# A change to a kernel

A Trainium2 kernel in Tile for eight cores. Each change is traced through the code before it is run; then its result is given, and at the end why.

## The inputs

From the reference program:

~~~python
kernel_name = 'mk_seq_postln_d1_jaxref_r4_7d7797'
~~~

The reference program's inputs, by name, type and shape, before any split over the cores:

~~~text
L0_attn_x: bfloat16 [4, 1024, 256]
L0_attn_w_qkv: bfloat16 [768, 256]
L0_attn_b_qkv: bfloat16 [768]
L0_attn_w_out: bfloat16 [256, 256]
L0_attn_b_out: bfloat16 [256]
L0_ffn_router_w: bfloat16 [256, 64]
L0_ffn_router_b: bfloat16 [64]
L0_ffn_w1: bfloat16 [64, 256, 64]
L0_ffn_b1: bfloat16 [64, 64]
L0_ffn_w2: bfloat16 [64, 64, 256]
L0_ffn_b2: bfloat16 [64, 256]
L0_ffn_sw1: bfloat16 [2, 256, 512]
L0_ffn_sb1: bfloat16 [2, 512]
L0_ffn_sw2: bfloat16 [2, 512, 256]
L0_ffn_sb2: bfloat16 [2, 256]
~~~

## The kernel

This version passes the check below.

~~~python
import concourse.bass as bass
from concourse import mybir
F32 = mybir.dt.float32
BF16 = mybir.dt.bfloat16
F16 = mybir.dt.float16
AF = mybir.ActivationFunctionType
ALU = mybir.AluOpType
AX = mybir.AxisListType.X
ENG = mybir.EngineType
P = 128
def input_shard_spec():
    return {"L0_attn_x": (("core_a", "core_b"), None, None)}
def kernel(tc, ins, outs):
    nc = tc.nc
    out = outs[0]
    x = ins["L0_attn_x"][:, :, :].rearrange("o s d -> (o s) d")
    with (
        tc.sbuf_pool(name="const", bufs=1) as cp,
        tc.sbuf_pool(name="work", bufs=3) as wp,
        tc.psum_pool(name="pss", bufs=3) as pss,
        tc.psum_pool(name="pso", bufs=2) as pso,
        tc.manual_schedule(engines={ENG.Activation, ENG.PE, ENG.SP, ENG.Pool}),
    ):
        ident = cp.tile([P, P], BF16, name="ident")
        warm = cp.tile([P, 512], BF16, name="warm")
        nc.vector.memset(warm[:], 0.0)
        nc.vector.memset(ident[:], 1.0)
        nc.gpsimd.affine_select(
            out=ident[:], in_=ident[:], compare_op=ALU.is_equal, fill=0.0, base=0, pattern=[[-1, P]], channel_multiplier=1
        )
        brqk = cp.tile([36, 4, 32], BF16, name="brqk")
        nc.vector.memset(brqk[:], 0.0)
        nc.vector.memset(brqk[0:4, :, 16:17], 1.0)
        wTp = cp.tile([P, 2, 2, 16, 32], BF16, name="wTp")
        nc.vector.memset(wTp[:, :, :, :, 16:32], 0.0)
        hv = nc.vector.partition_id() % 2
        idf = cp.tile([P, P], F16, name="idf")
        ngp = cp.tile([P, 4, 4, 4, 32], F16, name="ngp")
        va = cp.tile([P, 8, 16, 17], F16, name="va")
        mhalf = cp.tile([P, 2], F32, name="mhalf")
        xse = cp.tile([P, 2, 8, 17], F32, name="xse")
        cwT = cp.tile([66, 512], BF16, name="cwT")
        xs = cp.tile([P, 8, 256], BF16, name="xs")
        xres0 = cp.tile([P, 256], BF16, name="xres0")
        xa = x.rearrange("(a r) d -> r a d", a=2)
        wqkv = cp.tile([P, 6, 256], BF16, name="wqkv")
        wo = cp.tile([P, 2, 256], BF16, name="wo")
        brow = cp.tile([40, P], BF16, name="brow")
        bvc = cp.tile([P, 2, 1], BF16, name="bvc")
        bo_bc = cp.tile([P, 256], BF16, name="bo_bc")
        rw = cp.tile([P, 2, 64], BF16, name="rw")
        rb_bc = cp.tile([P, 64], BF16, name="rb_bc")
        w1s = cp.tile([P, 2, 64, 64], BF16, name="w1s")
        w2s = cp.tile([P, 32, 256], BF16, name="w2s")
        sw1s = cp.tile([P, 2, 2, 512], BF16, name="sw1s")
        sw2s = cp.tile([P, 2, 4, 256], BF16, name="sw2s")
        b2s = cp.tile([66, 256], BF16, name="b2s")
        scr = cp.tile([P, 1], BF16, name="scr")
        bqkv = ins["L0_attn_b_qkv"]
        nc.scalar.activation(scr[:], warm[:, 0:1], AF.Exp)
        nc.scalar.dma_start(out=wqkv[:], in_=ins["L0_attn_w_qkv"][:, :].rearrange("(t p) d -> p t d", p=P))
        nc.sync.dma_start(out=xs[:, 0:2, :], in_=xa[0:P, :, :])
        h = nc.sync.partition_id() % 2
        nc.sync.dma_start(
            out=xs[:, 2:5, :], in_=x[bass.ds(128 + h * 512, 384), :].rearrange("(t p) d -> p t d", p=P)
        )
        nc.sync.dma_start(
            out=xs[:, 5:8, :], in_=x[bass.ds(640 - h * 512, 384), :].rearrange("(t p) d -> p t d", p=P)
        )
        nc.gpsimd.dma_start(out=brqk[0:4, :, 0:16], in_=bqkv[256:512].rearrange("(u j d) -> u j d", j=4, d=16))
        nc.gpsimd.dma_start(out=brqk[32:36, :, 0:16], in_=bqkv[0:256].rearrange("(u j d) -> u j d", j=4, d=16))
        nc.gpsimd.tensor_copy(idf[:], ident[:])
        nc.gpsimd.memset(ngp[:].rearrange("p u t j c -> p (u t j c)"), 0.0)
        nc.gpsimd.memset(va[:, :, :, 16:17], 1.0)
        nc.gpsimd.memset(mhalf[:], -0.5)
        nc.gpsimd.memset(xse[64:128, :, :, :], 0.0)
        nc.gpsimd.memset(cwT[64:66, :], 1.0)
        nc.sync.dma_start(out=wo[:], in_=ins["L0_attn_w_out"][:, :].rearrange("(t p) d -> p t d", p=P))
        nc.sync.dma_start(out=bvc[:], in_=bqkv[512:768].rearrange("(k p o) -> p k o", p=P, o=1))
        nc.sync.dma_start(out=bo_bc[:], in_=ins["L0_attn_b_out"][:].partition_broadcast(P))
        for a in range(2):
            nc.sync.dma_start(out=xres0[a * 64 : a * 64 + 64, :], in_=xa[bass.ds(h * 64, 64), a, :])
        nc.sync.dma_start(out=rw[:], in_=ins["L0_ffn_router_w"][:, :].rearrange("(p k) e -> p k e", k=2))
        nc.sync.dma_start(out=rb_bc[:], in_=ins["L0_ffn_router_b"][:].partition_broadcast(P))
        nc.sync.dma_start(out=brow[0:32, :], in_=ins["L0_ffn_b1"][:, :].rearrange("(m e) h -> m (e h)", e=2))
        nc.sync.dma_start(out=brow[32:40, :], in_=ins["L0_ffn_sb1"][:, :].rearrange("s (c p) -> (s c) p", p=P))
        nc.sync.dma_start(out=sw1s[:], in_=ins["L0_ffn_sw1"][:, :, :].rearrange("s (p k) h -> p s k h", k=2))
        nc.sync.dma_start(out=sw2s[:], in_=ins["L0_ffn_sw2"][:, :, :].rearrange("s (c p) d -> p s c d", p=P))
        nc.sync.dma_start(out=b2s[0:64, :], in_=ins["L0_ffn_b2"][:, :])
        nc.sync.dma_start(out=b2s[64:66, :], in_=ins["L0_ffn_sb2"][:, :])
        w1v = ins["L0_ffn_w1"][:, :, :].rearrange("e (p k) h -> p k e h", k=2)
        w2v = ins["L0_ffn_w2"][:, :, :].rearrange("e h d -> (e h) d").rearrange("(m p) d -> p m d", p=P)
        for i in range(4):
            for k in range(2):
                nc.sync.dma_start(out=w1s[:, k, i * 16 : i * 16 + 16, :], in_=w1v[:, k, i * 16 : i * 16 + 16, :])
            nc.sync.dma_start(out=w2s[:, i * 8 : i * 8 + 8, :], in_=w2v[:, i * 8 : i * 8 + 8, :])
        wTv = cp.tile([P, 2, 256], BF16, name="wTv")
        woT = cp.tile([P, 2, 256], BF16, name="woT")
        xT = cp.tile([P, 2, 1024], BF16, name="xT")
        xTo = cp.tile([P, 2, P], BF16, name="xTo")
        bcol = cp.tile([P, 40], F32, name="bcol")
        bqk = cp.tile([P, 8], F32, name="bqk")
        pw = pso.tile([P, 512], F32, name="pw", tag="o")
        for i in range(7):
            nc.tensor.matmul(pw[:], lhsT=warm[:, 0:P], rhs=warm[:], start=True, stop=True)
        pt = pss.tile([P, 2, 1024], BF16, name="pt", tag="s")
        for k in range(2):
            for t in range(6):
                nc.tensor.transpose(pt[:, k, t * P : t * P + P], wqkv[:, t, k * P : k * P + P], ident[:])
        def w_copy(cp_, k):
            cp_(
                wTp[:, k, :, :, 0:16].rearrange("p s a d -> p (s a) d"),
                pt[:, k, 0:512].rearrange("p (a d) -> p a d", d=16),
            )
        def x_transposes(c):
            px = pss.tile([P, 2, 1024], BF16, name="px", tag="s")
            for k in range(2):
                for t in range(4):
                    nc.tensor.transpose(
                        px[:, k, t * P : t * P + P], xs[:, c * 4 + t, k * P : k * P + P], ident[:]
                    )
            nc.scalar.copy(xT[:, 0, c * 512 : c * 512 + 512], px[:, 0, 0:512])
            nc.vector.tensor_copy(xT[:, 1, c * 512 : c * 512 + 512], px[:, 1, 0:512])
        w_copy(nc.scalar.copy, 0)
        w_copy(nc.vector.tensor_copy, 1)
        x_transposes(0)
        x_transposes(1)
        nc.vector.tensor_copy(
            xTo[:].rearrange("p k (a s r) -> p k a s r", a=2, s=1),
            xT[:, :, 0:256].rearrange("p k (a s r) -> p k a s r", a=2, s=2)[:, :, :, bass.ds(hv, 1), :],
        )
        pb_ = pso.tile([P, 1024], BF16, name="pb_", tag="o")
        nc.tensor.transpose(pb_[:, 0:36], brqk[:].rearrange("r j c -> r (j c)"), ident[0:36, 0:36])
        nc.vector.tensor_copy(bqk[:, 4:8], pb_[:, 0:4])
        nc.vector.tensor_scalar(bqk[:, 0:4], pb_[:, 32:36], 0.25, None, ALU.mult)
        qa = cp.tile([P, 4, 512], F16, name="qa")
        qb = cp.tile([P, 4, 512], F16, name="qb")
        kT = cp.tile([P, 4, 1024], F16, name="kT")
        kT8 = kT[:].rearrange("p u (t k) -> p u t k", k=P)
        def q_proj(u):
            pq = pso.tile([P, 512], F32, name="pq", tag="o")
            for k in range(2):
                lq = wTp[:, k, 0, 4 * u : 4 * u + 4, :].rearrange("p a d -> p (a d)")
                nc.tensor.matmul(
                    pq[:, 0:P], lhsT=lq, rhs=xTo[:, k, :], start=(k == 0), stop=False, skip_group_check=True
                )
                nc.tensor.matmul(
                    pq[:, P:512], lhsT=lq, rhs=xT[:, k, 256:640], start=False, stop=(k == 1), skip_group_check=True
                )
            if u < 2:
                nc.vector.tensor_scalar(qa[:, u, :], pq[:], 0.25, bqk[:, u : u + 1], ALU.mult, ALU.add)
            else:
                nc.scalar.activation(qa[:, u, :], pq[:], AF.Identity, bias=bqk[:, u : u + 1], scale=0.25)
        def k_proj(u):
            pk = pss.tile([P, 2, 512], F32, name="pk", tag="s")
            for c in range(2):
                for k in range(2):
                    nc.tensor.matmul(
                        pk[:, c, :],
                        lhsT=wTp[:, k, 1, 4 * u : 4 * u + 4, :].rearrange("p a d -> p (a d)"),
                        rhs=xT[:, k, c * 512 : c * 512 + 512],
                        start=(k == 0),
                        stop=(k == 1),
                    )
            kb = bqk[:, 4 + u : 5 + u]
            if u < 2:
                nc.scalar.activation(kT[:, u, 0:512], pk[:, 0, :], AF.Identity, bias=kb)
                nc.vector.tensor_scalar(kT[:, u, 512:1024], pk[:, 1, :], kb, None, ALU.add)
            else:
                nc.scalar.activation(kT[:, u, :], pk[:].rearrange("p c q -> p (c q)"), AF.Identity, bias=kb)
        def v_proj(c):
            pv = pss.tile([P, 4, 256], F32, name="pv", tag="s")
            for i in range(4):
                for k in range(2):
                    nc.tensor.matmul(
                        pv[:, i, :],
                        lhsT=xT[:, k, (4 * c + i) * P : (4 * c + i) * P + P],
                        rhs=wTv[:, k, :],
                        start=(k == 0),
                        stop=(k == 1),
                    )
            nc.scalar.copy(
                va[:, 4 * c : 4 * c + 4, :, :].rearrange("p t a d -> p (t a) d")[:, :, 0:16],
                pv[:].rearrange("p t (a d) -> p (t a) d", d=16),
            )
        bvr = cp.tile([P, 2, P], BF16, name="bvr")
        nc.gpsimd.tensor_copy(bvr[:], bvc[:].to_broadcast([P, 2, P]))
        bo2 = cp.tile([P, 256], F32, name="bo2")
        xr = cp.tile([P, 4, 256], F32, name="xr")
        def side_consts():
            po = pso.tile([P, 1024], BF16, name="po", tag="o")
            for t in range(2):
                for k in range(2):
                    nc.tensor.transpose(
                        po[:, k * 256 + t * P : k * 256 + t * P + P], wo[:, t, k * P : k * P + P], ident[:]
                    )
            nc.tensor.transpose(po[:, 512:552], brow[:], ident[0:40, 0:40])
            nc.scalar.copy(woT[:].rearrange("p k d -> p (k d)"), po[:, 0:512])
            nc.scalar.copy(bcol[:], po[:, 512:552])
        def side_consts2():
            pbv = pso.tile([P, 512], F32, name="pbv", tag="o")
            for k in range(2):
                nc.tensor.matmul(pbv[:, 0:256], lhsT=bvr[:, k, :], rhs=woT[:, k, :], start=(k == 0), stop=(k == 1))
            nc.vector.tensor_tensor(bo2[:], pbv[:, 0:256], bo_bc[:], ALU.add)
            nc.gpsimd.tensor_tensor(xr[:, 0, :], xres0[:], bo2[:], ALU.add)
            for t in range(1, 4):
                nc.gpsimd.tensor_tensor(xr[:, t, :], xs[:, t + 1, :], bo2[:], ALU.add)
        mB = cp.tile([P, 2, 4, 2], F32, name="mB")
        mC = cp.tile([64, 2, 2, 4], F32, name="mC")
        ob = cp.tile([P, 4, 256], F16, name="ob")
        def max_steps(c, g):
            steps = []
            def far(jj, part):
                ka = 256 + 384 * part
                ps = pss.tile([P, 2, 512], F32, name="psx", tag="s")
                for ui in range(2):
                    for j2 in range(2):
                        r = (2 * jj + j2) * 32
                        nc.tensor.matmul(
                            ps[ui * 64 : ui * 64 + 64, j2, 0:384],
                            lhsT=qa[r : r + 32, 2 * g + ui, 0:64],
                            rhs=kT[r : r + 32, 2 * g + ui, ka : ka + 384],
                            start=True,
                            stop=True,
                            tile_position=(r, ui * 64),
                        )
                nc.vector.tensor_reduce(
                    mB[:, g, 2 * jj : 2 * jj + 2, part], ps[:, :, 0:384], AX, ALU.max, negate=True
                )
            def far_end():
                nc.vector.tensor_tensor(mB[:, g, :, 0], mB[:, g, :, 0], mB[:, g, :, 1], ALU.min)
                for ui in range(2):
                    nc.vector.tensor_copy(mC[:, g, ui, :], mB[ui * 64 : ui * 64 + 64, g, :, 0])
            def near(u, jj):
                ps = pss.tile([P, 2, 2, 256], F32, name="ps1", tag="s")
                for t2 in range(2):
                    t = 2 * c + t2
                    for j2 in range(2):
                        r = (2 * jj + j2) * 32
                        nc.tensor.matmul(
                            ps[:, j2, t2, :].rearrange("p (a k) -> p a k", a=2),
                            lhsT=qa[r : r + 32, u, t * P : t * P + P],
                            rhs=kT8[r : r + 32, u, 0 : t + 2 : t + 1, :],
                            start=True,
                            stop=True,
                        )
                nc.vector.tensor_reduce(
                    ngp[:, u, 2 * c : 2 * c + 2, 2 * jj : 2 * jj + 2, 16].rearrange("p t j -> p j t"),
                    ps[:],
                    AX,
                    ALU.max,
                    negate=True,
                )
            if c == 0:
                for jj in range(2):
                    for part in range(2):
                        steps.append(lambda jj=jj, part=part: far(jj, part))
            for ui in range(2):
                for jj in range(2):
                    def st(u=2 * g + ui, jj=jj, first=(ui == 0 and jj == 0)):
                        near(u, jj)
                        if first and c == 0:
                            far_end()
                    steps.append(st)
            return steps
        def max_insert(c, g):
            if c == 0:
                nc.vector.tensor_tensor(
                    ngp[0:64, 2 * g : 2 * g + 2, 0, :, 16],
                    ngp[0:64, 2 * g : 2 * g + 2, 0, :, 16],
                    mC[:, g, :, :],
                    ALU.min,
                )
            pg = pss.tile([P, 2, 256], F32, name="pg", tag="s")
            for ui in range(2):
                u = 2 * g + ui
                nc.tensor.matmul(
                    pg[:, ui, :],
                    lhsT=idf[:],
                    rhs=qa[:, u, c * 256 : c * 256 + 256],
                    start=(ui == 0),
                    stop=False,
                    skip_group_check=True,
                )
            for ui in range(2):
                u = 2 * g + ui
                for t2 in range(2):
                    nc.tensor.matmul(
                        pg[:, ui, t2 * P : t2 * P + P],
                        lhsT=ngp[:, u, 2 * c + t2, :, :].rearrange("p j c -> p (j c)"),
                        rhs=idf[:],
                        start=False,
                        stop=True,
                        skip_group_check=True,
                    )
            nc.scalar.copy(qb[:, 2 * g : 2 * g + 2, c * 256 : c * 256 + 256], pg[:])
        def scores(pieces):
            w = sum(q1 - q0 for _, _, _, q0, q1 in pieces[0])
            ps = pss.tile([P, 2, 512], F32, name="ps2", tag="s")
            off = 0
            for i in range(len(pieces[0])):
                for j2 in range(2):
                    j, u, kt, q0, q1 = pieces[j2][i]
                    nc.tensor.matmul(
                        ps[:, j2, off : off + q1 - q0],
                        lhsT=kT[j * 32 : j * 32 + 32, u, kt * P : kt * P + P],
                        rhs=qb[j * 32 : j * 32 + 32, u, q0:q1],
                        start=True,
                        stop=True,
                    )
                off += q1 - q0
            pT = wp.tile([P, 2, 512], F16, name="pT", bufs=6)
            nc.scalar.activation(pT[:, :, 0:w], ps[:, :, 0:w], AF.Exp)
            return pT
        def attend_steps(c, g):
            st = {}
            own = [(2 * c + t2 + 1, (2 * c + t2) * P) for t2 in range(2)]
            def views():
                if "pos" not in st:
                    pos = pso.tile([P, 512], F32, name="pos", tag="o")
                    st["pos"] = pos
                    st["pov"] = pos[:, 0:272].rearrange("p (t a d) -> p t a d", t=2, a=8)
                    st["pox"] = pos[:, 272:408].rearrange("p (j d) -> p j d", j=4)
                return st["pov"], st["pox"]
            def near_s(u, jj):
                st[u, jj] = scores(
                    [
                        [(j, u, 0, c * 256, c * 256 + 256)] + [(j, u, kt, q0, q0 + P) for kt, q0 in own]
                        for j in (2 * jj, 2 * jj + 1)
                    ]
                )
            def near_v(u, jj):
                first = "pos" not in st
                pov, _ = views()
                pA = st[u, jj]
                for j2 in range(2):
                    j = 2 * jj + j2
                    for t2 in range(2):
                        for i, kt in enumerate((0, own[t2][0])):
                            nc.tensor.matmul(
                                pov[:, t2, (u % 2) * 4 + j, :],
                                lhsT=pA[:, j2, i * 256 + t2 * P : i * 256 + t2 * P + P],
                                rhs=va[:, kt, 4 * u + j, :],
                                start=first,
                                stop=False,
                                skip_group_check=True,
                            )
                            first = False
            def far_s(jj, kts):
                st["x", jj, kts] = scores(
                    [
                        [(j, 2 * g + ui, kt, 0, 64) for kt in kts for ui in range(2)]
                        for j in (2 * jj, 2 * jj + 1)
                    ]
                )
            def far_v(jj, kts):
                _, pox = views()
                pX = st["x", jj, kts]
                for j2 in range(2):
                    j = 2 * jj + j2
                    for i, kt in enumerate(kts):
                        nc.tensor.matmul(
                            pox[:, j, :].rearrange("p (a d) -> p a d", a=2),
                            lhsT=pX[:, j2, i * P : i * P + P],
                            rhs=va[:, kt, 8 * g : 8 * g + 8, :].rearrange("p (a j) d -> p j a d", a=2)[:, j, :, :],
                            start=False,
                            stop=False,
                            skip_group_check=True,
                        )
            def close():
                pov, pox = views()
                rd = wp.tile([P, 2, 8], F32, name="rd")
                obv = ob[:, 2 * c : 2 * c + 2, g * P : g * P + P].rearrange("p t (a d) -> p t a d", d=16)
                if c == 0:
                    for ui in range(2):
                        nc.vector.tensor_copy(
                            xse[0:64, g, ui * 4 : ui * 4 + 4, :],
                            pox[ui * 64 : ui * 64 + 64, :, ui * 17 : ui * 17 + 17],
                        )
                    s0 = wp.tile([P, 8, 17], F32, name="s0")
                    nc.vector.tensor_tensor(s0[:], pov[:, 0, :, :], xse[:, g, :, :], ALU.add)
                    srcs = [s0[:], pov[:, 1, :, :]]
                    for t2 in range(2):
                        nc.vector.reciprocal(rd[:, t2, :], srcs[t2][:, :, 16])
                        nc.vector.tensor_tensor(
                            obv[:, t2, :, :],
                            srcs[t2][:, :, 0:16],
                            rd[:, t2, :].unsqueeze(2).to_broadcast([P, 8, 16]),
                            ALU.mult,
                        )
                else:
                    nc.vector.reciprocal(rd[:], pov[:, :, :, 16])
                    nc.vector.tensor_tensor(
                        obv, pov[:, :, :, 0:16], rd[:].unsqueeze(3).to_broadcast([P, 2, 8, 16]), ALU.mult
                    )
            pairs = []
            for ui in range(2):
                for jj in range(2):
                    u = 2 * g + ui
                    pairs.append((lambda u=u, jj=jj: near_s(u, jj), lambda u=u, jj=jj: near_v(u, jj)))
            if c == 0:
                for jj in range(2):
                    for kts in ((2, 3, 4, 5), (6, 7)):
                        pairs.append(
                            (lambda jj=jj, kts=kts: far_s(jj, kts), lambda jj=jj, kts=kts: far_v(jj, kts))
                        )
            return pairs, close
        def attend(c, g, fill, per=1):
            pairs, close = attend_steps(c, g)
            fill = list(fill)
            prev = None
            for s, v in pairs:
                s()
                for _ in range(per):
                    if fill:
                        fill.pop(0)()
                if prev:
                    prev()
                prev = v
            for f in fill[:1]:
                f()
            prev()
            close()
            for f in fill[1:]:
                f()
        oT = cp.tile([P, 2, 512], F16, name="oT")
        x1 = cp.tile([P, 4, 256], F16, name="x1")
        x1T = cp.tile([P, 2, 512], F16, name="x1T")
        mine0 = cp.tile([P, 2, 256], BF16, name="mine0")
        every0 = cp.tile([P, 8, 2, 256], BF16, name="every0")
        mine1 = [cp.tile([P, 256], BF16, name=f"mine1{t2}") for t2 in range(2)]
        every1 = [cp.tile([P, 8, 256], BF16, name=f"every1{t2}") for t2 in range(2)]
        cwd = [nc.dram_tensor(f"cwd{c}", [64, 256], BF16) for c in range(2)]
        cwb = [cp.tile([P, 32, 256], BF16, name=f"cwb{c}") for c in range(2)]
        def layernorm(dst, y):
            n = y.shape[1]
            st = wp.tile([P, n, 6], F32, name=f"st{n}")
            mv = wp.tile([P, n, 2], F32, name=f"mv{n}")
            for i in range(n):
                nc.vector.bn_stats(st[:, i, :], y[:, i, :])
            for i in range(n):
                nc.vector.bn_aggr(mv[:, i, :], st[:, i, :])
            ve = wp.tile([P, n], F32, name=f"ve{n}")
            nc.gpsimd.tensor_scalar(ve[:], mv[:, :, 1], 1e-5, None, ALU.add)
            rs = wp.tile([P, n], F32, name=f"rs{n}")
            nc.gpsimd.tensor_tensor(rs[:], ve[:], mhalf[:, 0:n], ALU.pow)
            for i in range(n):
                nc.vector.tensor_scalar(
                    dst[:, i, :], y[:, i, :], mv[:, i, 0:1], rs[:, i : i + 1], ALU.subtract, ALU.mult
                )
        def post_steps(c):
            ts = (2 * c, 2 * c + 1)
            sl = slice(c * 256, c * 256 + 256)
            st = {}
            def p1():
                pto = pss.tile([P, 2, 2, P], F16, name="pto", tag="s")
                for t in ts:
                    for k in range(2):
                        nc.tensor.transpose(pto[:, k, t % 2, :], ob[:, t, k * P : k * P + P], idf[:])
                nc.vector.tensor_copy(oT[:, :, sl], pto[:].rearrange("p k t q -> p k (t q)"))
            def p2():
                pa = pss.tile([P, 2, 256], F32, name="pa", tag="s")
                for t in ts:
                    for k in range(2):
                        nc.tensor.matmul(
                            pa[:, t % 2, :],
                            lhsT=oT[:, k, t * P : t * P + P],
                            rhs=woT[:, k, :],
                            start=(k == 0),
                            stop=(k == 1),
                        )
                y = wp.tile([P, 2, 256], F32, name="y")
                nc.vector.tensor_tensor(y[:], pa[:], xr[:, 2 * c : 2 * c + 2, :], ALU.add)
                layernorm(x1[:, 2 * c : 2 * c + 2, :], y[:])
            def p3():
                ptx = pss.tile([P, 2, 2, P], F16, name="ptx", tag="s")
                for t in ts:
                    for k in range(2):
                        nc.tensor.transpose(
                            ptx[:, k, t % 2, :], x1[:, t, :].rearrange("p (c k) -> p k c", k=2)[:, k, :], idf[:]
                        )
                nc.vector.tensor_copy(x1T[:, :, sl], ptx[:].rearrange("p k t q -> p k (t q)"))
            def r1():
                pl = pss.tile([P, 2, 64], F32, name="pl", tag="s")
                for t2 in range(2):
                    t = 2 * c + t2
                    for k in range(2):
                        nc.tensor.matmul(
                            pl[:, t2, :],
                            lhsT=x1T[:, k, t * P : t * P + P],
                            rhs=rw[:, k, :],
                            start=(k == 0),
                            stop=(k == 1),
                        )
                lg = wp.tile([P, 2, 64], F32, name="lg")
                nc.vector.tensor_tensor(lg[:], pl[:], rb_bc[:].unsqueeze(1).to_broadcast([P, 2, 64]), ALU.add)
                m8 = wp.tile([P, 2, 8], F32, name="m8")
                for t2 in range(2):
                    nc.vector.max(m8[:, t2, :], lg[:, t2, :])
                dl = wp.tile([P, 2, 64], F32, name="dl")
                nc.vector.tensor_tensor(dl[:], lg[:], m8[:, :, 0:1].to_broadcast([P, 2, 64]), ALU.subtract)
                z = wp.tile([P, 2, 64], F32, name="z")
                for t2 in range(2):
                    nc.vector.match_replace(z[:, t2, :], m8[:, t2, :], lg[:, t2, :], -3.0e38)
                sel = wp.tile([P, 2, 64], F32, name="sel")
                nc.vector.tensor_tensor(sel[:], z[:], lg[:], ALU.not_equal)
                st["dl"], st["sel"] = dl, sel
            def r2():
                sel = st["sel"]
                th = wp.tile([P, 2, 64], F32, name="th")
                nc.scalar.activation(th[:], st["dl"][:], AF.Tanh, scale=0.5)
                de = wp.tile([P, 2, 64], F32, name="de")
                nc.vector.tensor_scalar(de[:], th[:], -1.0, 1.0, ALU.mult, ALU.add)
                nc.vector.reciprocal(de[:], de[:])
                em = wp.tile([P, 2, 64], F32, name="em")
                nc.vector.scalar_tensor_tensor(em[:], th[:], 1.0, sel[:], ALU.add, ALU.mult)
                sm = wp.tile([P, 2], F32, name="sm")
                for t2 in range(2):
                    nc.vector.scalar_tensor_tensor(
                        em[:, t2, :], em[:, t2, :], 1.0, de[:, t2, :], ALU.mult, ALU.mult, accum_out=sm[:, t2 : t2 + 1]
                    )
                rc = wp.tile([P, 2], F32, name="rc")
                nc.vector.reciprocal(rc[:], sm[:])
                cw = wp.tile([P, 2, 64], BF16, name="cw")
                for t2 in range(2):
                    nc.vector.tensor_scalar(cw[:, t2, :], em[:, t2, :], rc[:, t2 : t2 + 1], None, ALU.mult)
                st["cw"] = cw
            def r3():
                pc = pss.tile([P, 2, P], BF16, name="pc", tag="s")
                for t2 in range(2):
                    nc.tensor.transpose(pc[0:64, t2, :], st["cw"][:, t2, :], ident[:])
                nc.vector.tensor_copy(
                    cwT[0:64, c * 256 : c * 256 + 256], pc[0:64, :, :].rearrange("p t q -> p (t q)")
                )
                nc.sync.dma_start(out=cwd[c][:, :], in_=cwT[0:64, c * 256 : c * 256 + 256])
                cv = cwd[c][:, :].rearrange("(m e) t -> e m t", e=2)
                for m0, m1 in ((0, 4), (4, 16), (16, 32)):
                    for e in range(2):
                        nc.sync.dma_start(
                            out=cwb[c][e * 64 : e * 64 + 64, m0:m1, :], in_=cv[e, m0:m1, :].partition_broadcast(64)
                        )
            return [p1, p2, p3, r1, r2, r3]
        def ffn_steps(c):
            sl = slice(c * 256, c * 256 + 256)
            st = {}
            def one(grp):
                shared = grp < 2
                ph = pss.tile([P, 4, 256], F32, name="ph", tag="s")
                for i in range(4):
                    mi = 4 * (grp - 2) + i
                    for k in range(2):
                        if shared:
                            lhsT = sw1s[:, grp, k, i * P : i * P + P]
                        else:
                            lhsT = w1s[:, k, 2 * mi : 2 * mi + 2, :].rearrange("p e h -> p (e h)")
                        nc.tensor.matmul(ph[:, i, :], lhsT=lhsT, rhs=x1T[:, k, sl], start=(k == 0), stop=(k == 1))
                hs = wp.tile([P, 4, 256], BF16, name="hs")
                for i in range(4):
                    bi = 32 + 4 * grp + i if shared else 4 * (grp - 2) + i
                    nc.scalar.activation(hs[:, i, :], ph[:, i, :], AF.Silu, bias=bcol[:, bi : bi + 1])
                if not shared:
                    hw = wp.tile([P, 4, 256], BF16, name="hw")
                    m0 = 4 * (grp - 2)
                    nc.vector.tensor_tensor(hw[:], hs[:], cwb[c][:, m0 : m0 + 4, :], ALU.mult)
                    hs = hw
                st[grp] = hs
            def two(grp, tiles=(0, 1)):
                if grp == 0:
                    if c == 0:
                        acc = pso.tile([P, 2, 256], F32, name="acc", tag="o")
                        st["acc"] = [acc[:, 0, :], acc[:, 1, :]]
                        st["all"] = acc
                    else:
                        st["acc"] = [pso.tile([P, 256], F32, name=f"acc{t2}", tag="o")[:] for t2 in range(2)]
                acc = st["acc"]
                for t2 in tiles:
                    for i in range(4):
                        w2 = sw2s[:, grp, i, :] if grp < 2 else w2s[:, 4 * (grp - 2) + i, :]
                        nc.tensor.matmul(
                            acc[t2],
                            lhsT=st[grp][:, i, t2 * P : t2 * P + P],
                            rhs=w2,
                            start=(grp == 0 and i == 0 and (t2 == 0 or c == 1)),
                            stop=(grp == 9 and i == 3),
                            skip_group_check=True,
                        )
                    if grp == 2:
                        t = 2 * c + t2
                        nc.tensor.matmul(
                            acc[t2],
                            lhsT=cwT[:, t * P : t * P + P],
                            rhs=b2s[:],
                            start=False,
                            stop=False,
                            skip_group_check=True,
                        )
                    if grp == 1 and c == 1:
                        nc.tensor.matmul(
                            acc[t2], lhsT=idf[:], rhs=x1[:, 2 + t2, :], start=False, stop=False, skip_group_check=True
                        )
            def close(t2=None):
                if c == 0:
                    z2 = wp.tile([P, 2, 256], F32, name="y")
                    nc.vector.tensor_tensor(z2[:], st["all"][:], x1[:, 0:2, :], ALU.add)
                    layernorm(mine0[:], z2[:])
                else:
                    layernorm(mine1[t2][:].unsqueeze(1), st["acc"][t2].unsqueeze(1))
            return [lambda i=i: one(i) for i in range(10)], two, close
        of = out[:, :, :].rearrange("b s d -> (b s) d")
        o4 = of.rearrange("(r t p) d -> p r t d", r=8, t=4)
        o64 = of.rearrange("(b s q p) d -> s p b q d", b=4, s=2, q=8)
        k_proj(0)
        k_proj(1)
        q_proj(0)
        q_proj(1)
        nc.scalar.copy(wTv[:, 0, :], pt[:, 0, 512:768])
        nc.scalar.copy(wTv[:, 1, :], pt[:, 1, 512:768])
        mA0 = max_steps(0, 0)
        extra = [
            lambda: q_proj(2),
            lambda: k_proj(2),
            lambda: q_proj(3),
            lambda: k_proj(3),
            lambda: v_proj(0),
            lambda: v_proj(1),
            side_consts,
            side_consts2,
        ]
        mA0.pop(0)()
        for m, e in zip(mA0, extra):
            m()
            e()
        mA1 = max_steps(0, 1)
        mB0 = max_steps(1, 0)
        mB1 = max_steps(1, 1)
        mA1[0]()
        extra[7]()
        max_insert(0, 0)
        mA1[1]()
        attend(0, 0, mA1[2:] + mB0[0:1] + [lambda: max_insert(0, 1)])
        attend(0, 1, mB0[1:] + mB1[0:1] + [lambda: max_insert(1, 0)] + mB1[1:])
        pA = post_steps(0)
        pB = post_steps(1)
        attend(1, 0, [lambda: max_insert(1, 1), pA[0], pA[1]])
        attend(1, 1, [pA[2], pA[3], pA[4]])
        with tc.collective(
            replica_groups=[list(range(8))], shared_outs=[every0[:], every1[0][:], every1[1][:]], sems=3
        ) as cc:
            recv = cc.sems
            oneA, twoA, closeA = ffn_steps(0)
            oneB, twoB, closeB = ffn_steps(1)
            one = oneA + oneB
            two = [lambda i=i: twoA(i) for i in range(10)] + [lambda i=i: twoB(i) for i in range(7)]
            one[0]()
            pA[5]()
            one[1]()
            side = {2: pB[0], 3: pB[1], 5: pB[2], 6: pB[3], 7: pB[4], 8: pB[5]}
            for i in range(2, 20):
                if i in side:
                    side[i]()
                one[i]()
                if i - 2 < 17:
                    two[i - 2]()
                if i == 11:
                    closeA()
                    cc.remote_dma_broadcast_einops(
                        every0[:], mine0[:], remote_sem=recv[0], repeat="R p t d -> S p R t d"
                    )
                    cc.wait_inc(recv[0], 16, acquire=[every0[:]])
                    nc.sync.dma_start(out=o4[:, :, 1, :], in_=every0[:, :, 1, :])
                    for s in range(2):
                        for q in range(2):
                            nc.sync.dma_start(
                                out=o64[s, :, :, q, :],
                                in_=every0[s * 64 : s * 64 + 64, :, 0, :].rearrange("p (b h) d -> p h b d", b=4)[
                                    :, q, :, :
                                ],
                            )
            for t2 in range(2):
                for grp in (7, 8, 9):
                    twoB(grp, (t2,))
                closeB(t2)
                cc.remote_dma_broadcast_einops(
                    every1[t2][:], mine1[t2][:], remote_sem=recv[1 + t2], repeat="R p d -> S p R d"
                )
            for t2 in range(2):
                cc.wait_inc(recv[1 + t2], 16, acquire=[every1[t2][:]])
                nc.sync.dma_start(out=o4[:, :, 2 + t2, :], in_=every1[t2][:])
~~~

## The check

Each version is built for the chip and then run in the instruction-level simulator with its race detector on. The run must end, and the outputs must be finite and agree with the reference within bounds. A version can fail by a data race, a semaphore race, a deadlock, NaN or inf, wrong values, a read of memory that it has not written, or a refusal by the build. The simulator fills memory that was never written with NaN and refuses most reads of bytes that still belong to an earlier tile. Tile gives a tile its slot at its first write; tiles of one tag take their slots in the order in which the code first writes them, while other ready work may be reordered; a deadlock over slots is found when the kernel is built.

## Change 1, to the kernel above

~~~diff
--- before.py
+++ after.py
@@ -147,10 +147,7 @@
                 nc.tensor.matmul(
                     pq[:, P:512], lhsT=lq, rhs=xT[:, k, 256:640], start=False, stop=(k == 1), skip_group_check=True
                 )
-            if u < 2:
-                nc.vector.tensor_scalar(qa[:, u, :], pq[:], 0.25, bqk[:, u : u + 1], ALU.mult, ALU.add)
-            else:
-                nc.scalar.activation(qa[:, u, :], pq[:], AF.Identity, bias=bqk[:, u : u + 1], scale=0.25)
+            nc.scalar.activation(qa[:, u, :], pq[:], AF.Identity, bias=bqk[:, u : u + 1], scale=0.25)
         def k_proj(u):
             pk = pss.tile([P, 2, 512], F32, name="pk", tag="s")
             for c in range(2):
@@ -163,7 +160,7 @@
                         stop=(k == 1),
                     )
             kb = bqk[:, 4 + u : 5 + u]
-            if u < 2:
+            if u == 0:
                 nc.scalar.activation(kT[:, u, 0:512], pk[:, 0, :], AF.Identity, bias=kb)
                 nc.vector.tensor_scalar(kT[:, u, 512:1024], pk[:, 1, :], kb, None, ALU.add)
             else:
@@ -231,6 +228,12 @@
                 nc.vector.tensor_tensor(mB[:, g, :, 0], mB[:, g, :, 0], mB[:, g, :, 1], ALU.min)
                 for ui in range(2):
                     nc.vector.tensor_copy(mC[:, g, ui, :], mB[ui * 64 : ui * 64 + 64, g, :, 0])
+                nc.vector.tensor_tensor(
+                    ngp[0:64, 2 * g : 2 * g + 2, 0, :, 16],
+                    ngp[0:64, 2 * g : 2 * g + 2, 0, :, 16],
+                    mC[:, g, :, :],
+                    ALU.min,
+                )
             def near(u, jj):
                 ps = pss.tile([P, 2, 2, 256], F32, name="ps1", tag="s")
                 for t2 in range(2):
@@ -251,26 +254,19 @@
                     ALU.max,
                     negate=True,
                 )
+            for ui in range(2):
+                for jj in range(2):
+                    steps.append(lambda u=2 * g + ui, jj=jj: near(u, jj))
             if c == 0:
                 for jj in range(2):
                     for part in range(2):
-                        steps.append(lambda jj=jj, part=part: far(jj, part))
-            for ui in range(2):
-                for jj in range(2):
-                    def st(u=2 * g + ui, jj=jj, first=(ui == 0 and jj == 0)):
-                        near(u, jj)
-                        if first and c == 0:
-                            far_end()
-                    steps.append(st)
+                        def st(jj=jj, part=part):
+                            far(jj, part)
+                            if jj == 1 and part == 1:
+                                far_end()
+                        steps.append(st)
             return steps
         def max_insert(c, g):
-            if c == 0:
-                nc.vector.tensor_tensor(
-                    ngp[0:64, 2 * g : 2 * g + 2, 0, :, 16],
-                    ngp[0:64, 2 * g : 2 * g + 2, 0, :, 16],
-                    mC[:, g, :, :],
-                    ALU.min,
-                )
             pg = pss.tile([P, 2, 256], F32, name="pg", tag="s")
             for ui in range(2):
                 u = 2 * g + ui
@@ -405,24 +401,6 @@
                             (lambda jj=jj, kts=kts: far_s(jj, kts), lambda jj=jj, kts=kts: far_v(jj, kts))
                         )
             return pairs, close
-        def attend(c, g, fill, per=1):
-            pairs, close = attend_steps(c, g)
-            fill = list(fill)
-            prev = None
-            for s, v in pairs:
-                s()
-                for _ in range(per):
-                    if fill:
-                        fill.pop(0)()
-                if prev:
-                    prev()
-                prev = v
-            for f in fill[:1]:
-                f()
-            prev()
-            close()
-            for f in fill[1:]:
-                f()
         oT = cp.tile([P, 2, 512], F16, name="oT")
         x1 = cp.tile([P, 4, 256], F16, name="x1")
         x1T = cp.tile([P, 2, 512], F16, name="x1T")
@@ -543,6 +521,7 @@
         def ffn_steps(c):
             sl = slice(c * 256, c * 256 + 256)
             st = {}
+            last = c == 1
             def one(grp):
                 shared = grp < 2
                 ph = pss.tile([P, 4, 256], F32, name="ph", tag="s")
@@ -554,14 +533,18 @@
                         else:
                             lhsT = w1s[:, k, 2 * mi : 2 * mi + 2, :].rearrange("p e h -> p (e h)")
                         nc.tensor.matmul(ph[:, i, :], lhsT=lhsT, rhs=x1T[:, k, sl], start=(k == 0), stop=(k == 1))
-                hs = wp.tile([P, 4, 256], BF16, name="hs")
+                hs = wp.tile([P, 4, 256], BF16, name="hs", bufs=5)
                 for i in range(4):
                     bi = 32 + 4 * grp + i if shared else 4 * (grp - 2) + i
                     nc.scalar.activation(hs[:, i, :], ph[:, i, :], AF.Silu, bias=bcol[:, bi : bi + 1])
                 if not shared:
-                    hw = wp.tile([P, 4, 256], BF16, name="hw")
+                    hw = wp.tile([P, 4, 256], BF16, name="hw", bufs=5)
                     m0 = 4 * (grp - 2)
-                    nc.vector.tensor_tensor(hw[:], hs[:], cwb[c][:, m0 : m0 + 4, :], ALU.mult)
+                    n = 2 if last and grp == 9 else 4
+                    for i in range(0, 4, n):
+                        nc.vector.tensor_tensor(
+                            hw[:, i : i + n, :], hs[:, i : i + n, :], cwb[c][:, m0 + i : m0 + i + n, :], ALU.mult
+                        )
                     hs = hw
                 st[grp] = hs
             def two(grp, tiles=(0, 1)):
@@ -609,40 +592,78 @@
         of = out[:, :, :].rearrange("b s d -> (b s) d")
         o4 = of.rearrange("(r t p) d -> p r t d", r=8, t=4)
         o64 = of.rearrange("(b s q p) d -> s p b q d", b=4, s=2, q=8)
+        mA0 = max_steps(0, 0)
+        mA1 = max_steps(0, 1)
+        mB0 = max_steps(1, 0)
+        mB1 = max_steps(1, 1)
         k_proj(0)
+        q_proj(0)
+        mA0[0]()
         k_proj(1)
-        q_proj(0)
+        mA0[1]()
         q_proj(1)
         nc.scalar.copy(wTv[:, 0, :], pt[:, 0, 512:768])
         nc.scalar.copy(wTv[:, 1, :], pt[:, 1, 512:768])
-        mA0 = max_steps(0, 0)
-        extra = [
-            lambda: q_proj(2),
-            lambda: k_proj(2),
-            lambda: q_proj(3),
-            lambda: k_proj(3),
-            lambda: v_proj(0),
-            lambda: v_proj(1),
-            side_consts,
-            side_consts2,
-        ]
-        mA0.pop(0)()
-        for m, e in zip(mA0, extra):
-            m()
-            e()
-        mA1 = max_steps(0, 1)
-        mB0 = max_steps(1, 0)
-        mB1 = max_steps(1, 1)
+        mA0[2]()
+        q_proj(2)
+        mA0[3]()
+        k_proj(2)
+        mA0[4]()
+        q_proj(3)
+        mA0[5]()
+        k_proj(3)
+        mA0[6]()
+        v_proj(0)
+        mA0[7]()
+        v_proj(1)
         mA1[0]()
-        extra[7]()
+        side_consts()
+        mA1[1]()
         max_insert(0, 0)
-        mA1[1]()
-        attend(0, 0, mA1[2:] + mB0[0:1] + [lambda: max_insert(0, 1)])
-        attend(0, 1, mB0[1:] + mB1[0:1] + [lambda: max_insert(1, 0)] + mB1[1:])
+        mA1[2]()
+        side_consts2()
         pA = post_steps(0)
         pB = post_steps(1)
-        attend(1, 0, [lambda: max_insert(1, 1), pA[0], pA[1]])
-        attend(1, 1, [pA[2], pA[3], pA[4]])
+        sA0, closeA0 = attend_steps(0, 0)
+        sA1, closeA1 = attend_steps(0, 1)
+        sB0, closeB0 = attend_steps(1, 0)
+        sB1, closeB1 = attend_steps(1, 1)
+        fill = mA1[3:] + mB0[0:2] + [lambda: max_insert(0, 1)]
+        fill += mB0[2:] + mB1[0:1] + [lambda: max_insert(1, 0)] + mB1[1:]
+        pend = []
+        for s, v in sA0:
+            s()
+            if fill:
+                fill.pop(0)()
+            if pend:
+                pend.pop(0)()
+            pend.append(v)
+        for i, (s, v) in enumerate(sA1):
+            s()
+            if fill:
+                fill.pop(0)()
+            pend.pop(0)()
+            if i == 0:
+                closeA0()
+            pend.append(v)
+        after = {
+            1: [lambda: max_insert(1, 1)],
+            2: [pA[0]],
+            3: [pA[1]],
+            6: [pA[2]],
+        }
+        for i, (s, v) in enumerate(sB0 + sB1):
+            s()
+            for f in after.get(i, []):
+                f()
+            pend.pop(0)()
+            if i == 0:
+                closeA1()
+            if i == 4:
+                closeB0()
+            pend.append(v)
+        pend.pop(0)()
+        closeB1()
         with tc.collective(
             replica_groups=[list(range(8))], shared_outs=[every0[:], every1[0][:], every1[1][:]], sems=3
         ) as cc:
@@ -650,18 +671,16 @@
             oneA, twoA, closeA = ffn_steps(0)
             oneB, twoB, closeB = ffn_steps(1)
             one = oneA + oneB
-            two = [lambda i=i: twoA(i) for i in range(10)] + [lambda i=i: twoB(i) for i in range(7)]
-            one[0]()
-            pA[5]()
-            one[1]()
-            side = {2: pB[0], 3: pB[1], 5: pB[2], 6: pB[3], 7: pB[4], 8: pB[5]}
-            for i in range(2, 20):
-                if i in side:
-                    side[i]()
+            two = [lambda i=i: twoA(i) for i in range(10)] + [lambda i=i: twoB(i) for i in range(6)]
+            before = {1: [pA[3]], 2: [pA[4], two[0]], 3: [two[1]], 4: [pA[5], pB[0]], 5: [pB[1]], 7: [pB[2]], 8: [pB[3]]}
+            before |= {9: [pB[4]], 11: [pB[5]]}
+            for i in range(20):
+                for f in before.get(i, []):
+                    f()
                 one[i]()
-                if i - 2 < 17:
-                    two[i - 2]()
-                if i == 11:
+                if i >= 6:
+                    two[i - 4]()
+                if i == 13:
                     closeA()
                     cc.remote_dma_broadcast_einops(
                         every0[:], mine0[:], remote_sem=recv[0], repeat="R p t d -> S p R t d"
@@ -676,13 +695,13 @@
                                     :, q, :, :
                                 ],
                             )
-            for t2 in range(2):
-                for grp in (7, 8, 9):
-                    twoB(grp, (t2,))
-                closeB(t2)
-                cc.remote_dma_broadcast_einops(
-                    every1[t2][:], mine1[t2][:], remote_sem=recv[1 + t2], repeat="R p d -> S p R d"
-                )
+            for grp, t2 in ((6, 0), (7, 0), (8, 0), (6, 1), (9, 0), (7, 1), (8, 1), (9, 1)):
+                twoB(grp, (t2,))
+                if grp == 9:
+                    closeB(t2)
+                    cc.remote_dma_broadcast_einops(
+                        every1[t2][:], mine1[t2][:], remote_sem=recv[1 + t2], repeat="R p d -> S p R d"
+                    )
             for t2 in range(2):
                 cc.wait_inc(recv[1 + t2], 16, acquire=[every1[t2][:]])
                 nc.sync.dma_start(out=o4[:, :, 2 + t2, :], in_=every1[t2][:])
~~~

### Trace

1. The hunks in order.
   - `q_proj`: all four evacuations become `nc.scalar.activation`; pso tag "o", `qa`.
   - `k_proj`: u=1 moves to the single two-bank activation; pss tag "s", `kT`.
   - `far_end`: gains the min into `ngp[0:64, ..., 0, :, 16]`, removed from `max_insert`.
   - `max_steps`: near steps come before far steps, and `far_end` follows the last far.
   - `attend` is deleted; its interleaving is written out with `pend`.
   - `ffn_steps`: `last`; `hs` and `hw` get `bufs=5`; the last `hw` multiply of c=1 is split in two.
   - Prologue and attention driver: new order of projections, max steps, `side_consts`, fills and closes.
   - FFN loop: new `before` table, lag 4, `closeA` at i == 13.
   - Tail: eight (grp, t2) pairs for B, groups 6 to 9.

2. Evacuations. `nc.scalar.activation(qa[:, u, :], pq[:], AF.Identity, bias=bqk[:, u : u + 1], scale=0.25)` computes 0.25·pq + bqk, the same value as the DVE form. `bqk` is F32 [P,1] per column, written by the two DVE lines before any projection. The u=1 activation of `kT[:, 1, :]` reads 1024 fp32 over two banks, the form u=2 and 3 use. ScalarE may read PSUM. Closed.

3. Does `far_end` read complete data? For g=0 the steps are near(0,0), near(0,1), near(1,0), near(1,1), then far(0,0), far(0,1), far(1,0), far(1,1) with `far_end`. All four nears have written `ngp[:, 0:2, 0:2, :, 16]`, and the four fars have filled `mB[:, 0, 0:4, 0:2]`. `mC` is written by the two copies just above the min. `max_insert(0, 0)` is issued after `mA0[7]()`. Closed.

4. Is every near step behind its operands? `mA0[0]` needs kT and qa at u=0: `k_proj(0)`, `q_proj(0)` precede. `mA0[2]` needs u=1: both projections precede. `mA1[0]` needs u=2, and `mA1[2]` u=3, all issued earlier. Tile index `0:t+2:t+1` gives tiles 0,1 for t=0 and 0,2 for t=1. Closed.

5. Slots of tag "s" (three). `pt` holds one until the two `wTv` copies, which are now behind `q_proj(1)`. Meanwhile pk(0), near(0,0), pk(1), near(0,1) take the other two, each evacuated by ACT or DVE instructions that need nothing from `pt`'s release. No cycle appears there. `v_proj(0)` follows the `wTv` copies. Closed.

6. Attention driver. `fill` has mA1[3:] (5), mB0[0:2] (2), max_insert(0,1) at index 7, then mB0[2:] (2), mB1[0], max_insert(1,0), mB1[1:] (3): 15 in all. sA0 has 8 pairs and uses items 0 to 7, so `qb` for (0,1) is issued before sA1. sA1 uses the other 7, so `qb` for (1,0) precedes sB0. max_insert(1,1) runs at i=1, before sB1 starts at i=4.

7. `pend` holds one v between trips. At sA1 i=0 the popped v is the last of A0, then `closeA0()`. At B i=0 the last of A1 goes and `closeA1()`; at i=4 the last of B0 and `closeB0()`; `closeB1()` ends it. Each `pos` is first written one trip after the earlier one closes, so tag "o" never needs more than two slots. pA[0] at i=2 reads `ob[:, 0:2, :]`, written by closeA0 and closeA1. pA[2] at i=6 follows pA[1] at i=3. Closed.

8. SBUF space: `hs` and `hw` grow by 2 × 2 × 2048 = 8192 bytes per partition. Summed with 32-byte padding, const tiles come to 156256 bytes (cwb 32768, w1s 16384, w2s 16384, every0 8192, every1 8192, kT 8192 and the rest). Work tiles: pT 12288, hs and hw 20480, seven router tiles 10752, y 6144, s0 1632, cw 768, rd 192, m8 192, and small statistics and sums 1056, together 53504. The total is 209760 against 208 KiB = 212992, leaving 3232 bytes by the Trainium skill's SBUF page, which gives that limit as approximate. It fits on the printed tiles.

9. FFN slots. With lag 4, at i the tile of group i−5 was consumed by `two[i - 5]` a trip earlier, so five `hw` are live at most. Middle trip i=13: `two[9]` is issued, then `closeA()`. At i=14 `two[10]` opens two acc slots, and accA's reader is already issued. At i=19 `two[15]` is twoB(5); the tail covers 6 to 9 for each t2, with 9 last for each. Closed.

10. Who writes `cwb[0]` before it is read? The writer is `r3` = pA[5]: `nc.sync.dma_start(out=cwb[c][e * 64 : e * 64 + 64, m0:m1, :], ...)`. The readers are `one(grp)` for grp ≥ 2: `nc.vector.tensor_tensor(hw[:, i : i + n, :], hs[:, i : i + n, :], cwb[c][:, m0 + i : m0 + i + n, :], ALU.mult)`. The loop by hand:
    - i=0: `one[0]`, grp 0, shared, no cwb.
    - i=1: pA[3] (r1), then `one[1]`, shared.
    - i=2: pA[4] (r2), twoA(0), then `one[2]`: grp = 2, `shared` false, m0 = 0, n = 4, reads `cwb[0][:, 0:4, :]`.
    - i=3: twoA(1), then `one[3]`, reads `cwb[0][:, 4:8, :]`.
    - i=4: pA[5] issues the first write of cwb[0], then pB[0], then `one[4]`.
    So the code at i=2 and i=3 reads cwb[0] two trips before any writer exists.

11. Could another line fill cwb[0] earlier? `cwb` is made with `cp.tile` and has no memset; the only writers are the six DMAs in each r3, and pB[5] writes cwb[1]. Could reordering rescue it? Dependencies follow the order of the code: the later DMA is a write after the read, so it is held behind the multiply rather than ahead of it. No schedule gives groups 2 and 3 of c=0 their routing weights. The tile also has no slot until its first write. This does not close.

12. The same question for c=1: pB[5] runs at i=11, and `one[12]` is oneB(2), so cwb[1] is written first. `cwT` for c=0 is read in twoA(2) at i=6, after pA[5]. x1T for c=1 comes from pB[2] at i=7, and `one[10]` reads it. Only cwb[0] fails.

13. Weighing. The early read of `cwb[0]` is certain on every schedule and is met in the middle of the FFN. It is a read of a tile never written, with no slot yet assigned. If bytes were read instead they would be NaN and spread through `hw` into acc, and a slot cycle at build is also conceivable; the read of unwritten memory is the root and the first event. The forecast is a failure by reading unwritten memory.

Verdict before the run: it reads memory that it has not written, or goes out of bounds (chance of passing: 3 in 100).

### Result

The version read memory that it had not written, or went out of bounds.

~~~text
concourse.bass_interp.WorkerFailure: Worker process crashed during simulation: 1 (exit code 1), 2 (exit code 1), 3 (exit code 1), 4 (exit code 1), 5 (exit code 1), 6 (exit code 1), 7 (exit code 1), 8 (exit code 1)
Worker 1 raised RuntimeError: Attempt to read data for sbuf tensor cwb0_256 (id: 55) accessed memory that's uninitialized
(The other workers' errors are in this exception's `raised`, and on stderr.)
~~~

## Trying a fix

Step 10 found it: `cwb0_256` in the message is `cwb[0]`, whose only writer `pA[5]` comes at i=4, behind the readers `one[2]` and `one[3]`. A repair can issue `pA[5]` after `pA[4]` and before `one[2]`; the schedule entry for trip 2 allows both.

~~~diff
--- before.py
+++ after.py
@@ -673,5 +673,5 @@
             one = oneA + oneB
             two = [lambda i=i: twoA(i) for i in range(10)] + [lambda i=i: twoB(i) for i in range(6)]
-            before = {1: [pA[3]], 2: [pA[4], two[0]], 3: [two[1]], 4: [pA[5], pB[0]], 5: [pB[1]], 7: [pB[2]], 8: [pB[3]]}
+            before = {1: [pA[3]], 2: [pA[4], two[0], pA[5]], 3: [two[1]], 4: [pB[0]], 5: [pB[1]], 7: [pB[2]], 8: [pB[3]]}
             before |= {9: [pB[4]], 11: [pB[5]]}
             for i in range(20):
~~~

`pA[5]` now follows `cw` from `pA[4]` and issues every write of `cwb[0]` before `one[2]` reads it. The new risk is the earlier `pc` tile in tag "s", but the `pl` and `ph` tiles before it have readers already issued. Five `hw` tiles, groups 2 to 6, are live until `two[2]` at i=6, which matches `bufs=5`. Space is unchanged and the failing version was already built. A fault hidden behind the first remains possible. Chance of passing: 90 in 100.

The patched version passed the check.

The run confirms that `cwb[0]` is written before it is read, with the rest of the change in place; the patched version was not run on a chip. The patch cures the fault by order. It gives up the placing of `one[2]` and `one[3]` between `pA[4]` and `pA[5]`: the `pc` transposes now wait for `cw` ahead of those groups' matmuls. By the code, moving the multiplies of groups 2 and 3 behind `pA[5]` would also put the writes of `cwb[0]` before its reads.

## Why change 1 failed

The rule: dependencies follow written order, so a DMA written after a read cannot feed it. The passing kernel had the same multiply inside `one`, but ran `pA[5]()` between `one[0]()` and `one[1]()`, ahead of each such read.

A chip would be harmed too, by the code (not run): the multiplies would take whatever bytes lay in SBUF instead of routing weights, and the output would be wrong.

The trace in hindsight. The forecast was right, and steps 10 and 11 decided it. One slip: step 10 says the code "at i=2 and i=3 reads cwb[0] two trips before any writer exists"; that holds for i=2, while i=3 is one trip before. The recounted sums agree: 156256 + 53504 = 209760, leaving 3232 bytes; 15 fill items; five live `hw`. The result settles the doubt of step 13: the build completed with no slot cycle, and the simulator refused the read. The pass of the patched version bears out the space, attention-slot and attention-order steps, as the patch leaves those lines alone. It bears out step 9 as well, since the patch leaves the `hs`, `hw` and accumulator order as it was and moves only the `pc` tile of tag "s" within the loop.

To carry over. When a software-pipelined loop is rescheduled through a table of side steps, find for each tile the trip of its first writer and of its first reader, check that the writes a read needs come before it in the order of the code, and look inside the stage bodies for reads, such as a multiply by routing weights, that the table does not show.
